# A change to a kernel

A Trainium2 kernel in Tile. Each change is traced through the code before it is run; then its result is given, and at the end why.

## The inputs

From the reference program:

~~~python
kernel_name = 'mk_xattn_seq_d1_seqx_r4_c0a098'
~~~

The reference program's inputs, by name, type and shape:

~~~text
x: float32 [2, 1024, 256]
ctx_768: float32 [2, 154, 192]
L0_xattn_ln1_g: float32 [256]
L0_xattn_ln1_b: float32 [256]
L0_xattn_ln2_g: float32 [256]
L0_xattn_ln2_b: float32 [256]
L0_xattn_ln3_g: float32 [256]
L0_xattn_ln3_b: float32 [256]
L0_xattn_sa_wq: float32 [256, 1024]
L0_xattn_sa_wk: float32 [256, 1024]
L0_xattn_sa_wv: float32 [256, 1024]
L0_xattn_sa_wo: float32 [1024, 256]
L0_xattn_sa_bo: float32 [256]
L0_xattn_ca_wq: float32 [256, 1024]
L0_xattn_ca_wk: float32 [192, 1024]
L0_xattn_ca_wv: float32 [192, 1024]
L0_xattn_ca_wo: float32 [1024, 256]
L0_xattn_ca_bo: float32 [256]
L0_xattn_ff_w1: float32 [256, 2048]
L0_xattn_ff_b1: float32 [2048]
L0_xattn_ff_w2: float32 [1024, 256]
L0_xattn_ff_b2: float32 [256]
~~~

## The kernel

This version passes the check below.

~~~python
from contextlib import ExitStack
import concourse.bass as bass
import concourse.tile as tile
from concourse import mybir
from concourse.masks import make_identity
from concourse._compat import with_exitstack
F32 = mybir.dt.float32
AF = mybir.ActivationFunctionType
ALU = mybir.AluOpType
AX = mybir.AxisListType
P = 128
EPS = 1e-5
@with_exitstack
def tile_transformer_block(ctx: ExitStack, tc: tile.TileContext, a: dict, out: bass.AP):
    nc = tc.nc
    x, cond = a["x"], a["ctx_768"]
    w = {k[len("L0_xattn_"):]: v for k, v in a.items() if k.startswith("L0_xattn_")}
    B, S, D = x.shape
    T, DC = cond.shape[1:]
    DA = w["sa_wq"].shape[1]
    DF = w["ff_w2"].shape[0]
    DH = 64
    NPAIR = DA // (2 * DH)
    NQ = 4
    HP = NPAIR // NQ
    NT = S // P
    GT = 4
    NG = NT // GT
    NC = D // P
    HR = P // 2
    NH = D // HR
    CC = DC // 2
    KP = T // 2
    KB = 32
    NB = -(-T // KB)
    VC = 2 * P
    HB = 512
    QG = 2 * KB
    TP = NB * KB
    NM = P // QG
    QH = S // 2
    GH = QH // QG
    NK = HB // KB
    TG = HB // T
    NF = DF // P
    SH = GH // 2
    TF = 2
    LAG = SH // 2
    scale = DH ** -0.5
    const = ctx.enter_context(tc.tile_pool(name="const", bufs=1))
    one = ctx.enter_context(tc.tile_pool(name="one", bufs=1))
    wpool = ctx.enter_context(tc.tile_pool(name="w", bufs=1))
    p2 = ctx.enter_context(tc.tile_pool(name="p2", bufs=2))
    small = ctx.enter_context(tc.tile_pool(name="small", bufs=4))
    pt_ = ctx.enter_context(tc.tile_pool(name="pt", bufs=2))
    pp_ = ctx.enter_context(tc.tile_pool(name="pp", bufs=6))
    ps_s = ctx.enter_context(tc.tile_pool(name="ps_s", bufs=2, space=bass.MemoryType.PSUM))
    ps_m = ctx.enter_context(tc.tile_pool(name="ps_m", bufs=2, space=bass.MemoryType.PSUM))
    ps_o = ctx.enter_context(tc.tile_pool(name="ps_o", bufs=2, space=bass.MemoryType.PSUM))
    def mm_tile(name):
        return ps_m.tile([P, HB], F32, tag="mm", name=name)
    def sum_tile(name):
        return ps_o.tile([P, HB], F32, tag="po", name=name)
    xt = {
        (b, g): const.tile([P, GT, D], F32, tag=f"x{b}{g}", name=f"x{b}{g}")
        for b in range(B) for g in range(NG)
    }
    def load_x(queue, b, t):
        queue.dma_start(
            out=xt[b, t // GT][:, t % GT:t % GT + 2, :],
            in_=x[b, t * P:(t + 2) * P, :].rearrange("(t p) d -> p t d", p=P),
        )
    names = ["ln1_g", "ln1_b", "ln2_g", "ln2_b", "ln3_g", "ln3_b", "ff_b1"]
    twice = names[:4]
    n_of = {n: w[n].shape[0] // (HR if n in twice else P) for n in names}
    n_rows = sum(n_of.values())
    cols = const.tile([P, n_rows], F32, tag="cols", name="cols")
    row_of, r = {}, 0
    for n in names:
        k = n_of[n]
        row_of[n] = r
        if n.startswith("ln1"):
            n_cols = r + k
        r += k
    rows = pp_.tile([n_rows - n_cols, P], F32, tag="P", name="rows")
    for t in range(0, NT // 2, 2):
        load_x(nc.sync, 0, t)
        load_x(nc.scalar, 0, NT // 2 + t)
    for n in names[:2]:
        for r0 in range(0, P, HR):
            (nc.scalar if n == names[0] else nc.sync).dma_start(
                out=cols[r0:r0 + HR, row_of[n]:row_of[n] + NH],
                in_=w[n].rearrange("(r p) -> p r", p=HR),
            )
    bias = {}
    def load_bias(n):
        bias[n] = one.tile([P, D], F32, tag="bias", name=n)
        nc.sync.dma_start(out=bias[n], in_=w[n].partition_broadcast(P))
    def load_rows(pool, tag, name, src, p, queue=nc.sync):
        c = src.shape[0] // p
        t = pool.tile([p, c, src.shape[1]], F32, tag=tag, name=name)
        queue.dma_start(out=t, in_=src.rearrange("(c p) f -> p c f", p=p))
        return t
    def load_slice(name, c0, n, p):
        own = w[name][:, c0:c0 + n]
        if p != HR:
            return load_rows(wpool, name[3:], f"{name}_{c0}", own, p)
        t = wpool.tile(
            [P, NH, n], F32, tag=name[3:], name=f"{name}_{c0}", bufs=2 if name[3:] == "wq" else 1)
        for r0 in range(0, P, HR):
            nc.sync.dma_start(out=t[r0:r0 + HR], in_=own.rearrange("(c p) f -> p c f", p=HR))
        return t
    wsl, wo = {}, {}
    def load_weights(kind, pr, what):
        if kind == "sa" or what == "q":
            wsl[kind, pr, what] = load_slice(f"{kind}_w{what}", pr * P, P, HR)
        elif pr % 2 == 0:
            wsl[kind, pr, what] = load_slice(f"{kind}_w{what}", pr * P, VC, CC)
    def load_ahead_parts():
        wo["sa"] = const.tile([P, NPAIR, D], F32, tag="wo", name="sa_wo")
        def tile_of_x(t):
            nc.sync.dma_start(
                out=xt[B - 1, t // GT][:, t % GT, :], in_=x[B - 1, t * P:(t + 1) * P, :])
        def chunk(i):
            nc.sync.dma_start(out=wo["sa"][:, i, :], in_=w["sa_wo"][i * P:(i + 1) * P, :])
        tiles = [lambda t=t: tile_of_x(t) for t in tile_order("sa")]
        chunks = [lambda i=i: chunk(i) for i in range(NPAIR)]
        pieces = tiles[:4] + chunks[:HP] + tiles[4:] + chunks[HP:]
        slots = [u * 2 * SH + n for u in range(1, 5) for n in (0, 1, 4, 5)]
        return dict(zip(slots, pieces))
    for what in "qkv":
        load_weights("sa", 0, what)
    for n in names[2:]:
        own = rows[row_of[n] - n_cols:row_of[n] - n_cols + n_of[n], :]
        p = HR if n in twice else P
        for f in range(0, P, p):
            nc.sync.dma_start(out=own[:, f:f + p], in_=w[n].rearrange("(r p) -> r p", p=p))
    cn = []
    for b in range(B):
        cn.append(pp_.tile([KP, 2, DC], F32, tag="P", name=f"cn{b}"))
        nc.sync.dma_start(out=cn[b], in_=cond[b].rearrange("(t p) d -> p t d", p=KP))
    load_bias("sa_bo")
    power = const.tile([P, 2], F32, tag="power", name="power")
    nc.gpsimd.memset(power, -0.5)
    ident = const.tile([P, P], F32, tag="ident", name="ident")
    make_identity(nc, ident)
    ctxT = const.tile([CC, 2, B * TP], F32, tag="ctxT", name="ctxT")
    nc.gpsimd.memset(ctxT, 0.0)
    kT = const.tile([P, NPAIR, B * TP], F32, tag="kT", name="kT")
    def turn_rows():
        pt = spare["bank"]("p_rows")
        nc.tensor.transpose(
            pt[:, :n_rows - n_cols], rows, ident[:n_rows - n_cols, :n_rows - n_cols]
        )
        return lambda: nc.scalar.copy(cols[:, n_cols:], pt[:, :n_rows - n_cols])
    def turn_context(b):
        pc = spare["bank"](f"pc{b}")
        for c in range(2):
            for i in range(2):
                nc.tensor.transpose(
                    pc[:CC, c * T + i * KP:c * T + (i + 1) * KP],
                    cn[b][:, i, c * CC:(c + 1) * CC], ident[:KP, :KP],
                )
        return lambda: nc.scalar.copy(
            ctxT[:, :, b * TP:b * TP + T], pc[:CC, :2 * T].rearrange("p (c k) -> p c k", c=2)
        )
    hT, vs, qk, oT = {}, {}, {}, {}
    spare = {"bank": mm_tile, "out": mm_tile, "turned": False}
    added = set()
    def norm_pieces(kind, b, first=False):
        ln = {"sa": "ln1", "ca": "ln2", "ff": "ln3"}[kind]
        g0, b0 = row_of[ln + "_g"], row_of[ln + "_b"]
        st = {}
        nh = NC if kind == "ff" else NH
        order = tile_order(kind)
        def stats(t):
            if t == 0:
                st["hT"] = hT[kind, b] = p2.tile(
                    [P, nh, NC * S // nh], F32, tag="hT", name=f"hT_{ln}_{b}")
            if t % 2 == 0:
                st["mv", t] = small.tile([P, 2, 2], F32, tag="mv", name=f"mv_{ln}_{b}_{t}")
            s6 = small.tile([P, 6], F32, tag="st", name=f"st_{ln}_{b}_{t}")
            nc.vector.bn_stats(s6, xt[b, order[t] // GT][:, order[t] % GT, :])
            nc.vector.bn_aggr(st["mv", t // 2 * 2][:, t % 2, :], s6)
        def deviation(t):
            mv = st["mv", t]
            var = small.tile([P, 2], F32, tag="var", name=f"var_{ln}_{b}_{t}")
            (nc.vector if first else nc.gpsimd).tensor_scalar(
                var, mv[:, :, 1], EPS, 1.0, op0=ALU.add, op1=ALU.mult
            )
            rstd = small.tile([P, 2], F32, tag="rstd", name=f"rstd_{ln}_{b}_{t}")
            nc.gpsimd.tensor_tensor(rstd, var, power, ALU.pow)
            st["rstd", t] = rstd
        def normalize(t):
            rstd = st["rstd", t]
            off = small.tile([P, 2], F32, tag="off", name=f"off_{ln}_{b}_{t}")
            nc.vector.scalar_tensor_tensor(
                off, st["mv", t][:, :, 0], -1.0, rstd, op0=ALU.mult, op1=ALU.mult
            )
            pool, tag = (one, "xn") if narrow(kind, b) and not first else (pp_, "P")
            xn = pool.tile([P, nh, 2, D // nh], F32, tag=tag, name=f"xn_{ln}_{b}_{t}")
            st["xn", t] = xn
            for i in range(2):
                xs = xt[b, order[t + i] // GT][:, order[t + i] % GT, :]
                xs, own = xs.rearrange("p (c d) -> p c d", c=nh), xn[:, :, i, :]
                if not narrow(kind, b) or first and i == 1:
                    nc.gpsimd.tensor_scalar(
                        own, xs, rstd[:, i:i + 1], off[:, i:i + 1], op0=ALU.mult, op1=ALU.add)
                else:
                    nc.scalar.activation(
                        own, xs, AF.Identity, bias=off[:, i:i + 1], scale=rstd[:, i:i + 1])
        def turn(t):
            n = 2 if first else 1
            bank = mm_tile if first and t == 2 else spare["bank"]
            ph = [bank(f"ph_{ln}_{b}_{t}_{i}") for i in range(n)]
            for i in range(2 * D // P):
                nc.tensor.transpose(
                    ph[i * n * P // (2 * D)][:, i % (2 * D // P // n) * P:][:, :P],
                    st["xn", t].rearrange("p c i d -> p (c i d)")[:, i * P:(i + 1) * P], ident)
            def store():
                k = NC * 2 * P // nh
                for c in range(nh):
                    own = st["hT"][:, c, t // 2 * k:(t // 2 + 1) * k]
                    turned = ph[c * n // nh][:, c % (nh // n) * k:][:, :k]
                    gain, shift = cols[:, g0 + c:g0 + c + 1], cols[:, b0 + c:b0 + c + 1]
                    if spare["turned"] or first and c < nh // 2:
                        nc.vector.tensor_scalar(
                            own, turned, gain, shift, op0=ALU.mult, op1=ALU.add
                        )
                    else:
                        nc.scalar.activation(own, turned, AF.Identity, bias=shift, scale=gain)
            return store
        return (
            [lambda t=t: stats(t) for t in range(NT)],
            *([lambda t=t, f=f: f(t) for t in range(0, NT, 2)] for f in (deviation, normalize, turn)),
        )
    def tile_order(kind):
        if kind == "ff":
            return list(range(NT))
        return [t for i in range(NT // 2) for t in (i, NT // 2 + i)]
    def narrow(kind, b):
        return kind == "sa" or kind == "ca" and b < B - 1
    def add_biases(kind, b):
        bo = {"sa": "sa_bo", "ca": "ca_bo", "ff": "ff_b2"}[kind]
        def add(t):
            xs = xt[b, t // GT][:, t % GT, :]
            nc.gpsimd.tensor_tensor(xs, xs, bias[bo], ALU.add)
        later.extend(lambda t=t: add(t) for t in range(NT))
        if b == B - 1 and kind != "ff":
            later.append(lambda: load_bias({"sa": "ca_bo", "ca": "ff_b2"}[kind]))
    def norm_beside(kind, b):
        after = {"sa": None, "ca": "sa", "ff": "ca"}[kind]
        stats, deviation, normalize, turn = norm_pieces(kind, b)
        n = 1 if narrow(kind, b) else 2
        lag = {}
        for fns, first in ((turn, 3), (stats, 0), (deviation, 1), (normalize, 2)):
            for i, fn in enumerate(fns):
                t = i if fns is stats else 2 * i + 1
                lag.setdefault(first + t // n, []).append((fn, fns is turn))
        for k in range(NT // n + 3):
            tiles = tile_order(kind)[k * n:(k + 1) * n]
            needs = [(after, b, half, t) for half in range(NQ) for t in tiles if after]
            def step(fns=lag[k]):
                done = [fn() for fn, _ in fns]
                return next((fn for fn in done if fn), None)
            side.append((any(turns for _, turns in lag[k]), needs, step))
        if not narrow(kind, b):
            side.append((False, (), lambda: add_biases(kind, b)))
    def two_banks(name):
        return [mm_tile(f"{name}_{r}") for r in range(2)]
    def project_both(pq, wt, h, m, t0=0, n=S // 2, at=0):
        for c in range(NH):
            for f in range(0, P, m):
                for r in range(2):
                    own = slice(r * HR, (r + 1) * HR)
                    nc.tensor.matmul(
                        pq[r][f:f + m, at:at + n], lhsT=wt[own, c, f:f + m],
                        rhs=h[own, c, t0:t0 + n], start=(c == 0), stop=(c == NH - 1),
                        tile_position=(r * HR, f),
                    )
    def take_both(dst, pq, mul=None, t0=0, n=S // 2, shared=False):
        for r in range(2):
            k0, own = r * S // 2 + t0, pq[r][:, :n]
            if mul is not None:
                if shared and r:
                    nc.vector.tensor_scalar(
                        dst[:, k0:k0 + n], own, mul, 1.0, op0=ALU.mult, op1=ALU.mult)
                else:
                    nc.scalar.activation(dst[:, k0:k0 + n], own, AF.Copy, scale=mul)
                continue
            dk = dst.rearrange("p (h n j) -> p n h j", h=2, j=KB)[:, k0 // QG:(k0 + n) // QG]
            own = own.rearrange("p (n h j) -> p n h j", h=2, j=KB)
            if shared and r:
                nc.vector.tensor_copy(dk, own)
            else:
                nc.scalar.copy(dk, own)
    def project_self_values(v, pv, wt, h, i0, n, soon):
        for i in range(i0, i0 + n):
            for c in range(NH):
                for r in range(2):
                    own = slice(r * HR, (r + 1) * HR)
                    nc.tensor.matmul(
                        pv[r][:, i * P:(i + 1) * P], lhsT=h[own, c, i * P:(i + 1) * P],
                        rhs=wt[own, c, :], start=(c == 0), stop=(c == NH - 1),
                        tile_position=(r * HR, 0),
                    )
        def store():
            tiles = [slice(r * GT + i0, r * GT + i0 + n) for r in range(2)]
            for r in range(2):
                nc.scalar.copy(
                    v[:, tiles[r], 0, :],
                    pv[r][:, i0 * P:(i0 + n) * P].rearrange("p (t d) -> p t d", d=P))
            if i0 + n == GT:
                move()
        def other_half():
            nc.sync.dma_start(out=v[:QG, :, 1, :], in_=v[QG:, :, 0, :])
            nc.sync.dma_start(out=v[QG:, :, 1, :], in_=v[:QG, :, 0, :])
        def move():
            if soon:
                other_half()
            else:
                later.append(other_half)
        return store
    def costing(n, fn):
        fn.banks = n
        return fn
    def self_unit(b, pr):
        qk["sa", b, pr] = (
            p2.tile([P, S], F32, tag="QT", name=f"q_sa{b}_{pr}"),
            p2.tile([P, S], F32, tag="KT", name=f"k_sa{b}_{pr}"),
            pt_.tile([P, NT, 2, P], F32, tag="V", name=f"v_sa{b}_{pr}"),
        )
    def self_queries(b, pr, m=KB, t0=0):
        pq = two_banks(f"pq_sa{b}_{pr}")
        project_both(pq, wsl["sa", pr, "q"], hT["sa", b], m, t0, S // 2 - t0)
        return lambda: take_both(qk["sa", b, pr][0], pq, scale, t0, S // 2 - t0)
    def self_pieces(b, pr):
        def q():
            self_unit(b, pr)
            return self_queries(b, pr)
        def k():
            pk = two_banks(f"pk_sa{b}_{pr}")
            project_both(pk, wsl["sa", pr, "k"], hT["sa", b], KB)
            return lambda: take_both(qk["sa", b, pr][1], pk)
        return [costing(2, q), costing(2, k)] + value_pieces(b, pr, 1)
    def value_pieces(b, pr, parts, soon=True):
        n = GT // parts
        return [
            costing(2, lambda i=i: project_self_values(
                qk["sa", b, pr][2], two_banks(f"pv_sa{b}_{pr}_{i}"), wsl["sa", pr, "v"],
                hT["sa", b], i * n, n, soon))
            for i in range(parts)
        ]
    def out_piece(kind, b, g, t):
        o = oT[kind, b, g]
        py = spare["out"](f"py_{kind}{b}_{g}_{t}")
        for e in range(2):
            for i in range(HP):
                nc.tensor.matmul(
                    py[:, e * D:(e + 1) * D], lhsT=o[:, i, (t + e) * P:(t + e + 1) * P],
                    rhs=wo[kind][:, g * HP + i, :], start=(i == 0), stop=(i == HP - 1),
                )
        xs = xt[b, t // GT][:, t % GT:t % GT + 2, :].rearrange("p t d -> p (t d)")
        def add():
            nc.vector.tensor_tensor(xs, py, xs, ALU.add)
            added.update((kind, b, g, t + e) for e in range(2))
        add.adds = True
        return add
    def out_order(kind):
        return [t for t in tile_order("ff" if kind == "ca" else "ca") if t % 2 == 0]
    def scores(u, q, k, g):
        sc = ps_s.tile([P, 2, HB], F32, tag="s", name=f"s_{u}")
        for a4 in range(4):
            a2, h = divmod(a4, 2)
            for j in range(2):
                r = slice(j * DH, (j + 1) * DH)
                c = g * QG + a2 * KB
                nc.tensor.matmul(
                    sc[a4 * KB:(a4 + 1) * KB, j, :], lhsT=q[r, c:c + KB],
                    rhs=k[r, h * HB:(h + 1) * HB], start=True, stop=True,
                    tile_position=(j * DH, a4 * KB),
                )
        return sc
    def exponents(u, sc, st, i):
        pr = pp_.tile([P, 2, HB], F32, tag="P", name=f"p_{u}")
        for j in range(2):
            nc.scalar.activation(
                pr[:, j, :], sc[:, j, :], AF.Exp, bias=st[:, 0, 0, i, j:j + 1],
                accum_out=st[:, 0, 1, i, j:j + 1],
            )
        return pr
    def exchange(st):
        for a4 in range(4):
            o4 = a4 ^ 1
            nc.scalar.copy(st[a4 * KB:(a4 + 1) * KB, 1], st[o4 * KB:(o4 + 1) * KB, 0])
    def join(u, st):
        dd = small.tile([P, 2, 4], F32, tag="dd", name=f"dd_{u}")
        neg = st[:, :, 0].rearrange("p s i j -> p s (i j)")
        nc.gpsimd.tensor_tensor(dd[:, 0, :], neg[:, 1, :], neg[:, 0, :], ALU.subtract)
        nc.gpsimd.tensor_tensor(dd[:, 1, :], neg[:, 0, :], neg[:, 1, :], ALU.subtract)
        nc.gpsimd.tensor_scalar(dd, dd, 0.0, 1.0, op0=ALU.min, op1=ALU.mult)
        ee = small.tile([P, 2, 4], F32, tag="ee", name=f"ee_{u}")
        nc.scalar.activation(ee, dd, AF.Exp)
        zz = small.tile([P, 2, 4], F32, tag="zz", name=f"zz_{u}")
        nc.gpsimd.tensor_tensor(zz, ee, st[:, :, 1].rearrange("p s i j -> p s (i j)"), ALU.mult)
        den = small.tile([P, 4], F32, tag="den", name=f"den_{u}")
        nc.gpsimd.tensor_tensor(den, zz[:, 0, :], zz[:, 1, :], ALU.add)
        return ee, den
    def weigh(po, v, pT, t):
        for e in range(2):
            for a2 in range(2):
                r = slice(a2 * QG, (a2 + 1) * QG)
                n = 2 * t + (e ^ a2)
                for j in range(2):
                    nc.tensor.matmul(
                        po[a2][j * DH:(j + 1) * DH, :QH // 2],
                        lhsT=v[r, t, e, j * DH:(j + 1) * DH], rhs=pT[r, j * NK + n, :],
                        start=(t == 0 and e == 0), stop=(t == NT - 1 and e == 1),
                        tile_position=(a2 * QG, j * DH),
                    )
    work, outs = [], []
    side, lates = [], []
    drain = []
    stores, adds = [], []
    later = []
    def run(piece):
        done = piece()
        if done is not None:
            (adds if getattr(done, "adds", False) else stores).append(done)
    def flush(queue):
        for fn in queue:
            fn()
        queue.clear()
    def run_work(n, n_side, bank=None, n_sum=0):
        while n > 0 and work:
            n -= work[0].banks
            run(work.pop(0))
        for _ in range(min(n_side, len(side))):
            needs_bank, needs, fn = side[0]
            if needs_bank and not bank and n <= 0 or not added.issuperset(needs):
                break
            if needs_bank and not bank:
                n -= 1
            spare["bank"] = bank or mm_tile
            run(fn)
            side.pop(0)
        for i in range(min(max(n, 0) + n_sum, len(outs))):
            spare["out"] = mm_tile if i < n else sum_tile
            run(outs.pop(0))
    def out_pieces(kind, b, half, tiles):
        outs.extend(lambda t=t: out_piece(kind, b, half, t) for t in tiles)
    units = [(b, pr) for b in range(B) for pr in range(NPAIR)]
    NU = len(units)
    SA = 2 * SH * NU
    joins, groups, halves = [], [], {}
    def scale_groups(u, st, members):
        ee, den = join(u, st)
        def reciprocals():
            rd = small.tile([P, 4], F32, tag="rd", name=f"rd_{u}")
            nc.vector.reciprocal(rd, den)
            for i, pr in enumerate(members):
                for j in range(2):
                    c = 2 * i + j
                    nc.gpsimd.tensor_scalar(
                        pr[:, j, :], pr[:, j, :], rd[:, c:c + 1], ee[:, 0, c:c + 1],
                        op0=ALU.mult, op1=ALU.mult,
                    )
                groups.append(pr)
        return reciprocals
    def turn_groups(p):
        h, g = divmod(p, SH)
        if g == 0:
            halves[h] = pt_.tile([P, 2 * NK, QH // 2], F32, tag="pT", name=f"pT_{h}")
        for i in range(2):
            c = (2 * g + i) * KB
            nc.vector.transpose(
                halves[h][:, :, c:c + KB], groups.pop(0).rearrange("p j (n k) -> p (j n) k", k=KB)
            )
    def self_values(h, part):
        b, pr = units[h // 2]
        if part == 0:
            bank = sum_tile if h < 2 * NU - 1 else mm_tile
            halves[h, "po"] = [bank(f"po_{h}_{a2}") for a2 in range(2)]
            if pr % HP == 0 and h % 2 == 0:
                oT["sa", b, pr // HP] = pt_.tile([P, HP, S], F32, tag="oT", name=f"o_sa{b}_{pr}")
        po = halves[h, "po"]
        for t in range(NT // 2 * part, NT // 2 * (part + 1)):
            weigh(po, qk["sa", b, pr][2], halves[h], t)
        if part == 0:
            return None
        dst = oT["sa", b, pr // HP][:, pr % HP, (h % 2) * QH:(h % 2 + 1) * QH]
        def store():
            for a2 in range(2):
                nc.scalar.copy(
                    dst.rearrange("p (g a i) -> p g a i", a=2, i=KB)[:, :, a2, :],
                    po[a2][:, :QH // 2].rearrange("p (g i) -> p g i", i=KB),
                )
        return store
    def self_first(p):
        b, pr = units[p // (2 * SH)]
        g = p % (2 * SH)
        q, k, _ = qk["sa", b, pr]
        st = small.tile([P, 2, 2, 2, 2], F32, tag="st8", name=f"st_{p}")
        sc = [scores(f"{p}_{i}", q, k, 2 * g + i) for i in range(2)]
        for i in range(2):
            nc.vector.tensor_reduce(st[:, 0, 0, i, :], sc[i], AX.X, ALU.max, negate=True)
        def then():
            members = [exponents(f"{p}_{i}", sc[i], st, i) for i in range(2)]
            exchange(st)
            late = scale_groups(*joins.pop(0)) if joins else None
            joins.append((p, st, members))
            return late
        return then
    held, kept = [], []
    def self_beside(ui):
        nxt = self_pieces(*units[ui + 1]) if ui + 1 < NU else cross_pieces(*units[0])
        if ui + 1 < NU:
            work.extend(nxt)
        else:
            work.extend(nxt[:1])
            held.extend(nxt[1:])
        if ui >= HP:
            ob, og = divmod((ui - HP) // HP, NQ)
            t0 = (ui % HP) * 2
            out_pieces("sa", ob, og, out_order("sa")[t0:t0 + 2])
        if ui == 1:
            norm_beside("sa", 1)
        if ui in (4, 6):
            add_biases("sa", (ui - 4) // 2)
        if ui == NPAIR + 1:
            norm_beside("ca", 0)
    def load_ahead(p):
        ui, n = divmod(p, 2 * SH)
        for what in "qkv":
            at = {"q": 2, "k": 3, "v": 2 * SH - 1}[what] + 3 * (ui == 0 and what != "v")
            if n != at or ui + 2 >= NU and what == "k":
                continue
            if ui + 2 < NU:
                load_weights("sa", units[ui + 2][1], what)
            elif ui + 2 == NU or what == "q":
                load_weights("ca", units[ui + 2 - NU][1], what)
        if p == SA - 2:
            load_weights("ca", units[2][1], "q")
        if p == SH:
            load_keys(0, 3)
        if p == SA - SH - 6:
            load_keys(3, 2)
    CG = [(t, min(TG, NT - t)) for t in range(0, NT, TG)]
    CA = len(CG) * NU
    crossed, pTc = {}, {}
    def cross_queries(b, pr, m=P, bank=mm_tile):
        q = qk["ca", b, pr] = p2.tile([P, S], F32, tag="QT", name=f"q_ca{b}_{pr}")
        pq = [bank(f"pq_ca{b}_{pr}_{r}") for r in range(2)]
        project_both(pq, wsl["ca", pr, "q"], hT["ca", b], m)
        return lambda: take_both(q, pq, scale)
    def load_keys(pr, n):
        t = load_rows(wpool, "ck", f"ca_wk_{pr}", w["ca_wk"][:, pr * P:(pr + n) * P], CC)
        for i in range(n):
            wsl["ca", pr + i, "k"] = t[:, :, i * P:(i + 1) * P]
    def context_keys(pr, bank):
        pk = bank(f"pk_{pr}")
        for c in range(2):
            nc.tensor.matmul(
                pk[:, :B * TP], lhsT=wsl["ca", pr, "k"][:, c, :], rhs=ctxT[:, c, :],
                start=(c == 0), stop=(c == 1),
            )
        return lambda: nc.scalar.copy(kT[:, pr, :], pk[:, :B * TP])
    def context_values(b, pr):
        v = vs["ca", b, pr // 2] = pt_.tile([P, NM + 2, VC], F32, tag="V", name=f"v_ca{b}_{pr}")
        nc.vector.memset(v[:, NM:, :], 0.0)
        pv = mm_tile(f"pv_ca{b}_{pr}")
        for n, k0 in enumerate((0, TP - P)):
            for c in range(2):
                nc.tensor.matmul(
                    pv[:, n * VC:(n + 1) * VC], lhsT=ctxT[:, c, b * TP + k0:b * TP + k0 + P],
                    rhs=wsl["ca", pr, "v"][:, c, :], start=(c == 0), stop=(c == 1),
                )
        last = P // KB - 1
        def store():
            for n in range(NM):
                own = slice(n * QG, (n + 1) * QG)
                nc.scalar.copy(v[own, n, :], pv[own, :VC])
            nc.scalar.copy(v[last * KB:, NM + last % 2, :], pv[last * KB:, VC:])
            later.insert(0, lambda: [
                nc.sync.dma_start(
                    out=v[(1 - n) * QG:(2 - n) * QG, n, :], in_=v[n * QG:(n + 1) * QG, n, :])
                for n in range(NM)
            ])
            later.insert(1, lambda: [
                nc.sync.dma_start(
                    out=v[a4 * KB:(a4 + 1) * KB, NM + a4 % 2, :],
                    in_=v[last * KB:, NM + last % 2, :])
                for a4 in range(last)
            ])
        return store
    def cross_pieces(b, pr):
        return [costing(2, lambda: cross_queries(b, pr, KB)), costing(1, lambda: context_values(b, pr))]
    def cross_first(c):
        ui, n = divmod(c, len(CG))
        b, pr = units[ui]
        t0, nt = CG[n]
        q, k = qk["ca", b, pr], kT[:, pr, b * TP:b * TP + T]
        sc = ps_s.tile([P, 2, HB], F32, tag="s", name=f"sc_{c}")
        for i in range(nt):
            for j in range(2):
                r = slice(j * DH, (j + 1) * DH)
                nc.tensor.matmul(
                    sc[:, j, i * T:(i + 1) * T], lhsT=q[r, (t0 + i) * P:(t0 + i + 1) * P],
                    rhs=k[r, :], start=True, stop=True,
                )
        neg = small.tile([P, 2, 4], F32, tag="zz", name=f"neg_{c}")
        nc.vector.tensor_reduce(
            neg[:, :, :nt], sc[:, :, :nt * T].rearrange("p j (i k) -> p j i k", k=T), AX.X, ALU.max,
            negate=True,
        )
        def then():
            pr_ = pp_.tile([P, 2, TG, NB * KB], F32, tag="P", name=f"p_{c}")
            nc.gpsimd.memset(pr_[:, :, :, T:], 0.0)
            den = small.tile([P, 2, TG], F32, tag="den", name=f"den_{c}")
            for j in range(2):
                for i in range(nt):
                    nc.scalar.activation(
                        pr_[:, j, i, :T], sc[:, j, i * T:(i + 1) * T], AF.Exp,
                        bias=neg[:, j, i:i + 1], accum_out=den[:, j, i:i + 1],
                    )
            def late():
                rden = small.tile([P, 2, TG], F32, tag="rden", name=f"rden_{c}")
                nc.vector.reciprocal(rden[:, :, :nt], den[:, :, :nt])
                for j in range(2):
                    for i in range(nt):
                        nc.gpsimd.tensor_scalar(
                            pr_[:, j, i, :T], pr_[:, j, i, :T], rden[:, j, i:i + 1], 1.0,
                            op0=ALU.mult, op1=ALU.mult,
                        )
                crossed[c] = pr_
            return late
        return then
    def cross_turn(c):
        ui, n = divmod(c, len(CG))
        t0, nt = CG[n]
        pr_ = crossed.pop(c)
        for j in range(2):
            nc.vector.transpose(
                pTc["ring"][:, ui % 3, :, j, t0 * KB:(t0 + nt) * KB].rearrange(
                    "p n (i q) -> p i n q", q=KB),
                pr_[:, j, :nt, :].rearrange("p i (n k) -> p i n k", k=KB),
            )
    def cross_regroup(c):
        ui, n = divmod(c - len(CG) - 2, len(CG))
        if n != 0 or not 0 <= ui < NU:
            return
        for a2 in range(2):
            for a4 in range(P // KB):
                half, e = divmod(a4, 2)
                own = slice(a4 * KB, (a4 + 1) * KB)
                src = slice((2 * half + a2) * KB, (2 * half + a2 + 1) * KB)
                blocks = pTc["ring"][src, ui % 3, :2 * NM].rearrange("p (m e) j q -> p m e (j q)", e=2)
                nc.sync.dma_start(
                    out=pTc["pairs"][own, a2].rearrange("p m j q -> p m (j q)"), in_=blocks[:, :, e])
    def cross_values(ui, a2):
        b, pr = units[ui]
        v, v0 = vs["ca", b, pr // 2], pr % 2 * P
        if a2 == 0 and pr % HP == 0:
            oT["ca", b, pr // HP] = pt_.tile([P, HP, S], F32, tag="oT", name=f"o_ca{b}_{pr}")
        quarters = (a2, 2 + a2)
        po = {a4: (mm_tile if a2 else sum_tile)(f"poc_{ui}_{a4}") for a4 in quarters}
        for m in range(NM + 1):
            for a4 in quarters:
                r0 = a4 // 2 * QG
                r = slice(r0, r0 + QG)
                for j in range(2):
                    nc.tensor.matmul(
                        po[a4][j * DH:(j + 1) * DH, :NT * KB],
                        lhsT=v[r, m + a2 * (m == NM), v0 + j * DH:v0 + (j + 1) * DH],
                        rhs=pTc["pairs"][r, a2, m, j] if m < NM else
                        pTc["ring"][r, ui % 3, NB - 1, j, :],
                        start=(m == 0), stop=(m == NM),
                        tile_position=(r0, j * DH),
                    )
        dst = oT["ca", b, pr // HP][:, pr % HP, :].rearrange(
            "p (t a q) -> p t a q", a=P // KB, q=KB)
        def store():
            for a4 in quarters:
                nc.vector.tensor_copy(
                    dst[:, :, a4, :], po[a4][:, :NT * KB].rearrange("p (t q) -> p t q", q=KB)
                )
        return store
    def cross_beside(ui):
        if ui == 2:
            norm_beside("ca", B - 1)
        if ui > HP + 1:
            ob, og = divmod((ui - HP - 2) // HP, NQ)
            t0 = ((ui - HP - 2) % HP) * 2
            out_pieces("ca", ob, og, out_order("ca")[t0:t0 + 2])
        if ui == NU - 5:
            norm_beside("ff", 0)
    def cross_drain(c):
        n = c - 2
        if 0 <= n < CA:
            cross_turn(n)
    def cross_weigh(c):
        ui, n = divmod(c - 2 * len(CG) - 1, len(CG))
        if n == 0 and 0 <= ui < NU:
            for part in range(2):
                run(lambda: cross_values(ui, part))
            flush(stores)
    NBL = NT // TF
    FF = B * NBL * NF
    gated, sums = [], {}
    def hold_gated():
        wf = pt_.tile([P, 2 * NK, QH // 2], F32, tag="pT", name="wf").rearrange("p a b -> p (a b)")
        n1, n2 = NC * 2 * DF, NF * D
        w1 = wf[:, :n1].rearrange("p (c f) -> p c f", c=NC)
        w2 = wf[:, n1:n1 + n2].rearrange("p (f d) -> p f d", f=NF)
        pTc["pairs"] = wf[:, n1 + n2:n1 + n2 + 2 * NM * 2 * NT * KB].rearrange(
            "p (a m j q) -> p a m j q", a=2, m=NM, j=2)
        def part1(c, f):
            nc.sync.dma_start(out=w1[:, c, f:f + HB], in_=w["ff_w1"][c * P:(c + 1) * P, f:f + HB])
        def part2(f):
            nc.sync.dma_start(
                out=w2[:, f:f + 2, :],
                in_=w["ff_w2"][f * P:(f + 2) * P, :].rearrange("(f p) d -> p f d", p=P),
            )
        parts = [lambda c=c, f=f: part1(c, f) for c in range(NC) for f in range(0, 2 * DF, HB)]
        parts.extend(lambda f=f: part2(f) for f in range(0, NF, 2))
        return w1, w2, parts
    def gate_slot(k):
        blk, f = divmod(k, NF)
        b, t0 = divmod(blk * TF, NT)
        b1 = row_of["ff_b1"]
        h = hT["ff", b]
        if f == 0:
            sums[blk, "u"] = pt_.tile([P, NF, TF * P], F32, tag="V", name=f"u{blk}")
        pa = ps_s.tile([P, 2, HB], F32, tag="s", name=f"pa{k}")
        for half in (1, 0):
            for c in range(NC):
                nc.tensor.matmul(
                    pa[:, half, :TF * P],
                    lhsT=w1[:, c, half * DF + f * P:half * DF + (f + 1) * P],
                    rhs=h[:, c, t0 * P:(t0 + TF) * P], start=(c == 0), stop=(c == NC - 1),
                )
        gate = pp_.tile([P, TF * P], F32, tag="P", name=f"gate{k}")
        nc.scalar.activation(
            gate, pa[:, 1, :TF * P], AF.Gelu, bias=cols[:, b1 + NF + f:b1 + NF + f + 1]
        )
        nc.vector.scalar_tensor_tensor(
            sums[blk, "u"][:, f, :], pa[:, 0, :TF * P], cols[:, b1 + f:b1 + f + 1], gate,
            op0=ALU.add, op1=ALU.mult,
        )
        gated.append(k)
    def sum_slot():
        k = gated.pop(0)
        blk, f = divmod(k, NF)
        b, t0 = divmod(blk * TF, NT)
        if f == 0:
            sums[blk] = [sum_tile(f"pf{blk}_{i}") for i in range(TF)]
        for i in range(TF):
            nc.tensor.matmul(
                sums[blk][i][:, :D], lhsT=sums[blk, "u"][:, f, i * P:(i + 1) * P], rhs=w2[:, f, :],
                start=(f == 0), stop=(f == NF - 1),
            )
        if f < NF - 1:
            return None
        def store():
            n = TF if blk < B * NBL - 1 else 1
            for i in range(0, TF, n):
                for t in range(t0 + i, t0 + i + n):
                    xs = xt[b, t // GT][:, t % GT, :]
                    nc.vector.tensor_tensor(xs, sums[blk][t - t0][:, :D], xs, ALU.add)
                t = t0 + i
                (nc.scalar if i else nc.sync).dma_start(
                    out=out[b, t * P:(t + n) * P, :].rearrange("(t p) d -> p t d", p=P),
                    in_=xt[b, t // GT][:, t % GT:t % GT + n, :],
                )
        return store
    with tc.manual_schedule():
        stats, deviation, normalize, turn = norm_pieces("sa", 0, True)
        spare["bank"] = sum_tile
        def emit(*pieces):
            for piece in pieces:
                run(piece)
            flush(stores)
        self_unit(*units[0])
        own = [ps_s.tile([P, 2, HB], F32, tag="s", name=f"first_{r}") for r in range(2)]
        banks = {"q": [own[r][:, 0, :] for r in range(2)], "k": [own[r][:, 1, :] for r in range(2)]}
        def part(what, i):
            at = banks[what] if i < 2 else banks["k2"]
            project_both(at, wsl["sa", 0, what], hT["sa", 0], P, i * P, P, i % 2 * P)
        def take(what, i):
            at = banks[what] if i < 2 else banks["k2"]
            take_both(qk["sa", 0, 0]["qk".index(what)], at, scale if what == "q" else None,
                      i * P, 2 * P, shared=True)
        for _ in range(27):
            nc.tensor.transpose(own[0][:, 1, :P], ident, ident)
        emit(stats[0], stats[1], deviation[0])
        emit(stats[2], stats[3], normalize[0], deviation[1], stats[4], normalize[1])
        copies = [turn[0](), turn[1]()]
        copies[0]()
        part("q", 0)
        part("k", 0)
        emit(stats[5], deviation[2])
        copies[1]()
        emit(stats[6], normalize[2], stats[7], deviation[3])
        copies = turn[2]()
        part("q", 1)
        emit(normalize[3])
        copies()
        part("k", 1)
        copies = turn[3]()
        banks["k2"] = two_banks("first_k")
        part("k", 2)
        copies()
        take("q", 0)
        take("k", 0)
        part("k", 3)
        take("k", 2)
        ahead = load_ahead_parts()
        ahead[0] = lambda: load_weights("sa", units[1][1], "k")
        ahead[1] = lambda: load_weights("sa", units[1][1], "q")
        side.append((True, (), turn_rows))
        side.extend((True, (), lambda b=b: turn_context(b)) for b in range(B))
        work.append(costing(2, lambda: self_queries(*units[0], P, 2 * P)))
        work.extend(value_pieces(*units[0], 2, False))
        for p in range(SA):
            if p % (2 * SH) == 0:
                self_beside(p // (2 * SH))
            if p == SA - SH:
                work.extend(held)
                held.clear()
            then = self_first(p)
            flush(stores)
            late = then()
            if p >= LAG:
                turn_groups(p - LAG)
            if adds:
                adds.pop(0)()
            if late:
                late()
            flush(kept)
            if later and (p < 4 or p % (2 * SH) in (2, 4, 6)):
                later.pop(0)()
            if p in ahead:
                ahead[p]()
            load_ahead(p)
            h, hg = divmod(p, SH)
            if h == 0 or hg < LAG:
                run_work(2 if p < SA - SH else 1, h % 2 or h == 0, sum_tile)
                if p == LAG:
                    load_weights("sa", units[1][1], "v")
                ui, n = divmod(p, 2 * SH)
                if n == SH + 1 and ui in (1, NU - 1):
                    pr = 0 if ui == 1 else 3
                    run(lambda: context_keys(pr, sum_tile))
                    kept.extend(context_keys(pr + i, mm_tile) for i in range(1, 3 if ui == 1 else 2))
            else:
                run(lambda: self_values(h - 1, hg - LAG))
        for c in range(CA):
            if c == 0:
                pTc["ring"] = pt_.tile(
                    [P, 2 * NK, QH // 2], F32, tag="pT", name="pT_ca"
                ).rearrange("p a b -> p (a b)")[:, :3 * 2 * NB * NT * KB].rearrange(
                    "p (u n j q) -> p u n j q", u=3, n=NB, j=2)
            if c == SH + 1:
                out_pieces("sa", B - 1, NQ - 1, out_order("sa"))
            if c == SH + 1:
                w1, w2, parts = hold_gated()
                add_biases("ca", 0)
                others = later[:] + [lambda: None] * (len(parts) - len(later))
                later[:] = [fn for pair in zip(parts, others) for fn in pair] + others[len(parts):]
            ui, n = divmod(c, len(CG))
            nxt = units[ui + 1] if ui + 1 < NU else None
            if c == 2 * len(CG):
                load_keys(5, 3)
            if n == 0:
                cross_beside(ui)
            elif n == 1 and 1 <= ui < NU - 2:
                load_weights("ca", units[ui + 2][1], "q")
            elif n == 2 and nxt and ui:
                load_weights("ca", nxt[1], "v")
            flush(adds)
            then = cross_first(c)
            if c == 2 * SH + 2:
                for pr, bank in ((5, sum_tile), (6, sum_tile), (7, mm_tile)):
                    run(lambda: context_keys(pr, bank))
            flush(stores)
            if c == 1:
                turn_groups(SA - 2)
            flush(drain)
            flush(lates)
            lates.append(then())
            if c == 0:
                drain.append(scale_groups(*joins.pop(0)))
            if c == 2:
                turn_groups(SA - 1)
            cross_drain(c)
            if c == 1:
                run(lambda: cross_queries(*nxt))
            elif c == 2:
                run(lambda: cross_queries(*units[2], bank=sum_tile))
            elif c == 3:
                run(lambda: self_values(2 * NU - 1, 0))
            elif c == 4:
                run(lambda: self_values(2 * NU - 1, 1))
            elif n == 0 and ui:
                if nxt:
                    run(lambda: cross_queries(*nxt))
                else:
                    run_work(2, 0)
                run_work(0, 1)
            elif n == 1:
                spare["turned"] = True
                run_work(0, 1, sum_tile if outs else None)
                flush(stores)
                run_work(0, 0, n_sum=1)
                if ui % 2 == 0:
                    run(lambda: context_values(*units[ui]))
                run_work(1, 0)
                flush(adds)
                flush(stores)
                cross_weigh(c)
            elif n == 2:
                run_work(0, 1, sum_tile if ui == HP + 1 else None)
                if c == SH + 1:
                    run_work(2, 0)
                elif ui == HP:
                    wo["ca"] = const.tile([P, NPAIR, D], F32, tag="wo", name="ca_wo")
                    later[:0] = [lambda i=i: nc.sync.dma_start(
                        out=wo["ca"][:, i, :], in_=w["ca_wo"][i * P:(i + 1) * P, :])
                        for i in range(NPAIR)]
            cross_regroup(c)
            for _ in range(min(2, len(later))):
                later.pop(0)()
        spare["turned"] = False
        for k in range(FF):
            c = CA + k
            flush(adds)
            gate_slot(k)
            flush(stores)
            flush(lates)
            if k == 2 * len(CG) + 1:
                norm_beside("ff", B - 1)
            if k == 0:
                out_pieces("ca", B - 1, NQ - 2, out_order("ca"))
            cross_drain(c)
            cross_weigh(c)
            cross_regroup(c)
            if k == len(CG) + 2:
                out_pieces("ca", B - 1, NQ - 1, out_order("ca"))
            if k > len(CG) + 1:
                for _ in range(min(2, len(gated) - (1 if k < FF - 2 else 2))):
                    run(sum_slot)
                flush(stores)
            run_work(0 if k == 1 else 2, 1)
            if later:
                later.pop(0)()
        while gated:
            run(sum_slot)
            flush(stores)
_INS = [
    "x", "ctx_768",
    "L0_xattn_ln1_g", "L0_xattn_ln1_b", "L0_xattn_ln2_g", "L0_xattn_ln2_b",
    "L0_xattn_ln3_g", "L0_xattn_ln3_b",
    "L0_xattn_sa_wq", "L0_xattn_sa_wk", "L0_xattn_sa_wv", "L0_xattn_sa_wo", "L0_xattn_sa_bo",
    "L0_xattn_ca_wq", "L0_xattn_ca_wk", "L0_xattn_ca_wv", "L0_xattn_ca_wo", "L0_xattn_ca_bo",
    "L0_xattn_ff_w1", "L0_xattn_ff_b1", "L0_xattn_ff_w2", "L0_xattn_ff_b2",
]
def kernel(**inputs):
    import numpy as _np
    import concourse.bacc as _bacc
    from concourse.bass_utils import run_bass_kernel_spmd as _run
    nc = _bacc.Bacc("TRN2", target_bir_lowering=False, num_devices=1)
    arrays, args = {}, {}
    for name in _INS:
        v = _np.ascontiguousarray(inputs[name])
        arrays[f"in_{name}_dram"] = v
        args[name] = nc.dram_tensor(
            f"in_{name}_dram", v.shape, mybir.dt.from_np(v.dtype), kind="ExternalInput"
        ).ap()
    shape = arrays["in_x_dram"].shape
    out = nc.dram_tensor("out_0_dram", shape, F32, kind="ExternalOutput").ap()
    with tile.TileContext(nc) as tc:
        tile_transformer_block(tc, args, out)
    r = _run(nc, [arrays], core_ids=[0])
    return r.results[0]["out_0_dram"]
~~~

## The check

Each version is built for the chip and then run in the instruction-level simulator with its race detector on. The run must end, and the outputs must be finite and agree with the reference within bounds. A version can fail by a data race, a semaphore race, a deadlock, NaN or inf, wrong values, a read of memory that it has not written, or a refusal by the build. The simulator fills memory that was never written with NaN and refuses most reads of bytes that still belong to an earlier tile. Tile gives a tile its slot at its first write; tiles of one tag take their slots in the order in which the code first writes them, while other ready work may be reordered; a deadlock over slots is found when the kernel is built. The race detector takes semaphore waits and drains, with what follows from them, as order. Queue order serves between TensorE's matmuls and transposes, except in the row-tile case below; on another engine it does not order a compute instruction's write after an earlier compute instruction's read, whatever the distance. It also counts as data races, when nothing orders them, two engines on one PSUM bank and 32-partition quadrant, reads included; two matmuls from different row tiles of one tiling mode into one bank and quadrant; and two Pool instructions in which different Q7 cores both read or both write the same 16 partitions, the cores being counted from each operand's start partition. A wait on an engine's compute instruction covers its earlier compute instructions. Most reads of SBUF or PSUM bytes last written under another tensor's name are refused, padding included.

## Change 1, to the kernel above

~~~diff
--- before.py
+++ after.py
@@ -253,17 +253,18 @@
         stats, deviation, normalize, turn = norm_pieces(kind, b)
         n = 1 if narrow(kind, b) else 2
         lag = {}
-        for fns, first in ((turn, 3), (stats, 0), (deviation, 1), (normalize, 2)):
+        last = 4 if narrow(kind, b) else 3
+        for fns, first in ((turn, last), (stats, 0), (deviation, 1), (normalize, 2)):
             for i, fn in enumerate(fns):
                 t = i if fns is stats else 2 * i + 1
                 lag.setdefault(first + t // n, []).append((fn, fns is turn))
-        for k in range(NT // n + 3):
+        for k in range(NT // n + last):
             tiles = tile_order(kind)[k * n:(k + 1) * n]
             needs = [(after, b, half, t) for half in range(NQ) for t in tiles if after]
-            def step(fns=lag[k]):
+            def step(fns=lag.get(k, ())):
                 done = [fn() for fn, _ in fns]
                 return next((fn for fn in done if fn), None)
-            side.append((any(turns for _, turns in lag[k]), needs, step))
+            side.append((any(turns for _, turns in lag.get(k, ())), needs, step))
         if not narrow(kind, b):
             side.append((False, (), lambda: add_biases(kind, b)))
     def two_banks(name):
@@ -330,10 +331,10 @@
             p2.tile([P, S], F32, tag="KT", name=f"k_sa{b}_{pr}"),
             pt_.tile([P, NT, 2, P], F32, tag="V", name=f"v_sa{b}_{pr}"),
         )
-    def self_queries(b, pr, m=KB, t0=0):
-        pq = two_banks(f"pq_sa{b}_{pr}")
-        project_both(pq, wsl["sa", pr, "q"], hT["sa", b], m, t0, S // 2 - t0)
-        return lambda: take_both(qk["sa", b, pr][0], pq, scale, t0, S // 2 - t0)
+    def self_queries(b, pr, m=KB, t0=0, n=S // 2):
+        pq = two_banks(f"pq_sa{b}_{pr}_{t0}")
+        project_both(pq, wsl["sa", pr, "q"], hT["sa", b], m, t0, n)
+        return lambda: take_both(qk["sa", b, pr][0], pq, scale, t0, n)
     def self_pieces(b, pr):
         def q():
             self_unit(b, pr)
@@ -786,10 +787,10 @@
         def part(what, i):
             at = banks[what] if i < 2 else banks["k2"]
             project_both(at, wsl["sa", 0, what], hT["sa", 0], P, i * P, P, i % 2 * P)
-        def take(what, i):
+        def take(what, i, n=2):
             at = banks[what] if i < 2 else banks["k2"]
             take_both(qk["sa", 0, 0]["qk".index(what)], at, scale if what == "q" else None,
-                      i * P, 2 * P, shared=True)
+                      i * P, n * P, shared=True)
         for _ in range(27):
             nc.tensor.transpose(own[0][:, 1, :P], ident, ident)
         emit(stats[0], stats[1], deviation[0])
@@ -802,7 +803,6 @@
         copies[1]()
         emit(stats[6], normalize[2], stats[7], deviation[3])
         copies = turn[2]()
-        part("q", 1)
         emit(normalize[3])
         copies()
         part("k", 1)
@@ -810,7 +810,7 @@
         banks["k2"] = two_banks("first_k")
         part("k", 2)
         copies()
-        take("q", 0)
+        take("q", 0, 1)
         take("k", 0)
         part("k", 3)
         take("k", 2)
@@ -819,8 +819,9 @@
         ahead[1] = lambda: load_weights("sa", units[1][1], "q")
         side.append((True, (), turn_rows))
         side.extend((True, (), lambda b=b: turn_context(b)) for b in range(B))
-        work.append(costing(2, lambda: self_queries(*units[0], P, 2 * P)))
-        work.extend(value_pieces(*units[0], 2, False))
+        work.append(costing(2, lambda: self_queries(*units[0], P, P, P)))
+        work.append(costing(2, lambda: self_queries(*units[0], P, 2 * P, 2 * P)))
+        work.extend(value_pieces(*units[0], 1, False))
         for p in range(SA):
             if p % (2 * SH) == 0:
                 self_beside(p // (2 * SH))
~~~

### Trace

1. The hunks in order.
 - `norm_beside`: the turn lag for narrow norms goes from 3 to 4, with `range(NT // n + last)` steps and `lag.get`. It touches the `side` list, tag `xn`, and the banks taken by turns.
 - `self_queries`: gains `n=S // 2`, and its bank names gain `_{t0}`. It touches PSUM tag `mm` and the QT columns.
 - `take`: gains `n=2`, which sets the column width copied.
 - `part("q", 1)` is removed.
 - `take("q", 0)` becomes `take("q", 0, 1)`.
 - `work` for unit 0: queries (t0=P, n=P), then queries (t0=2P, n=2P), then one value piece instead of two.

2. Constants. `k[r, h * HB:(h + 1) * HB]` with h of 0 and 1 spans S, so S=1024, NT=8 and GT=4. `load_keys(0,3)`, `(3,2)` and `(5,3)` give NPAIR=8, hence HP=2. QH=512 and QG=64, so GH=8, SH=4 and LAG=2. The expression `(ui - 4) // 2` and the use of `B - 1` fit B=2.

3. Lag table, narrow case (n=1, last=4). Stats fall at 0..7, deviation at 2,4,6,8, normalize at 3,5,7,9 and turn at 5,7,9,11. The range is 12, so k=0..11, and k=10 has no entry, which `lag.get(k, ())` handles. With n=2 and last=3, turns fall at 3..6 in a range of 7, as before.
 Does a turn now read an `xn` already replaced, since pool `one` has bufs=1? Step 5 holds both the first turn and the second normalize. The dict is filled with `turn` first, so the transposes that read `xn` are emitted before the write of the next `xn`. The same holds at 7 and 9, so this closes.

4. Is the norm still complete in time?
 - Side steps run when `h % 2 or h == 0` holds, with h odd and hg<2, which is two per unit after unit 0. `turn_rows` and the two context turns go at p=0,1,2.
 - `norm_beside("sa", 1)` starts at ui=1. Twelve steps take ui=1..6, and the first reader of `hT["sa", 1]` is queued at ui=7. It fits exactly.
 - For `norm_beside("ca", 0)` at ui=9, twelve steps take ui=9..14 and the reader is queued at ui=15. It fits only if no step is held back by `added.issuperset(needs)`. The margin is zero here, and the matter comes far later than unit 0.

5. `self_queries` defaults. The ordinary call has t0=0 and n=512, the same as `S // 2 - t0`. The unit 0 calls have (128,128) and (256,256). `project_both` writes bank columns 0..n, and `take_both` copies `pq[r][:, :n]` to `dst[:, r*512+t0 : +n]`. The widths agree and each bank takes at most 512 fp32. Together with the prologue, the columns covered are 0..127, 128..255 and 256..511, plus 512 for r=1. Nothing is missing in total, so only the timing remains.

6. What QT of unit 0 holds at loop entry. `take("q", 0, 1)` calls `take_both(..., 0, 128, shared=True)`, which writes columns 0..127 and 512..639. The old call wrote 0..255 and 512..767. No other statement before `for p in range(SA)` writes this QT tile: the other takes are of "k".

7. What each trip reads. `self_first(p)` calls `scores(..., 2 * g + i)`, and `scores` takes `c = g * QG + a2 * KB`, `lhsT=q[r, c:c + KB]`.
 - p=0: group indices 0 and 1, c=0,32,64,96, so columns 0..127. These are written.
 - p=1: group indices 2 and 3, c=128,160,192,224, so columns 128..255.
 - p=2: columns 256..383.

8. When are columns 128..255 written? The order within a trip is `then = self_first(p)`, `flush(stores)`, `late = then()`, and then the later part with `run_work`. At p=0, `stores` is empty at the flush. Then `run_work(2, True, sum_tile)` pops `self_queries(*units[0], P, P, P)`, whose cost of 2 leaves n=0. `run` executes the matmuls and puts the returned `take_both` lambda on `stores`, without calling it.
 Is there another flush before p=1 begins? `flush(kept)` precedes `run_work` and empties another list, and the lines after it at p=0 are `if p == LAG` and the test `n == SH + 1`. Neither touches `stores`. Trip p=1 has `p % 8` equal to 1, so it skips `self_beside` and starts with `self_first(1)`.
 The matmuls reading q columns 128..255 are therefore issued before the instruction that writes them exists.

9. Could reordering by Tile rescue this? Dependencies follow the traced order. At the read no writer of those bytes is recorded, and the later copy becomes a write after the read, so the copy waits for the matmul. No schedule puts the copy first.
 Could the bytes hold anything valid? The tile is the first `QT` tile of `p2` (`self_unit(*units[0])`), in a fresh slot. Nothing wrote it, so it is memory never written.

10. Control against the passing code: there, p=1 read columns 128..255 from `take("q", 0)`. The piece run at p=0 was for 256.., copied by the flush of p=1 and read first at p=2. After the change the second piece runs at p=1 and its copy comes at the flush of p=2, after `self_first(2)` has read 256..383. The fault repeats one trip later.

11. Remaining place, values. One piece of four tiles runs at p=2. Its store is flushed at p=3, appends `other_half` to `later`, and is popped the same trip by `p < 4`. The first reader is `self_values(0, 0)` at p=6, so this closes. The total of three pieces is unchanged, so unit 1's pieces keep their places.

12. Weighing. The read at p=1 of q columns 128..255, never written, is certain on every schedule and is the first fault met; p=2 repeats it. The `ca` norm margin is only possible and lies later. The unwritten bytes are NaN in the simulator, so the symptom could be reported as NaN, but the cause and first event is the read of unwritten memory. The forecast is a failure by such a read.

Verdict before the run: it reads memory that it has not written, or goes out of bounds (chance of passing: 3 in 100).

### Result

The version read memory that it had not written, or went out of bounds.

~~~text
RuntimeError: Attempt to read data for sbuf tensor q_sa0_0_133 (id: 22) accessed memory that's uninitialized
~~~

## Trying a fix

Steps 8 and 10 found this: `q_sa0_0_133` is unit 0's QT tile, read by `self_first(1)` and next by `self_first(2)` before their copies. A repair must flush `stores` ahead of `self_first(p)` in both trips; restoring `part("q", 1)` would undo the change.

~~~diff
--- before.py
+++ after.py
@@ -829,4 +829,6 @@
                 work.extend(held)
                 held.clear()
+            if p in (1, 2):
+                flush(stores)
             then = self_first(p)
             flush(stores)
~~~

Trip 1 now copies columns 128..255 and 640..767 before reading 128..255, and trip 2 copies 256..511 and 768..1023 before reading 256..383. The early flush only releases the two mm banks and the side bank sooner. The remaining risk is the moved turn: steps 5, 7, 9 and 11 take a sum bank that is flushed before `self_values` needs both, and the `ca` norm ends at p=117, before its reader at p=120. Chance of passing: 90 in 100.

The patched version passed the check.

The run confirms that flushing `stores` ahead of `self_first(p)` at p=1 and p=2 cures the fault; no chip ran it. The deferred piece stays; only early trips' usual order is given up. "must flush" is too strong: by the code, a query piece that made its own copy instead of returning it would also put the copy ahead of its reader (not run). "only releases" is incomplete: `turn_rows` and `turn_context(0)` copies move too. No run tested the later turns or single value piece alone.

## Why change 1 failed

The deciding rule comes from the code: a piece run at the end of trip p is copied only after `self_first(p + 1)` has issued its reads. Before the change, `take("q", 0)` covered what p=1 reads, and the one deferred piece was first read at p=2. A chip would be harmed too (not run): TensorE would compute scores from whatever SBUF held, because the producer comes later in the program.

The trace in hindsight. The forecast was right. Steps 6 to 8 decided it: the narrowed `take`, the columns of p=1, and `self_first(p)` ahead of `flush(stores)`. Step 10 rightly names the second late copy, and the patched version flushes early for that trip as well. Its pass fits the doubt of step 4, "only if no step is held back". By the code, the out pieces of units 8 and 9 run at p=69 and p=77 and their adds by p=79, ahead of the side steps that need them, so the twelve steps end at p=117, before the reader at p=120.

To carry over. When a producer moves from a prologue into a loop that defers its copies, list for each early trip which columns are read and in which trip, before or after that read, the copy is emitted.
